# Residual chunked state-space mixers and a gated feed-forward block over token sequences

A Trainium2 kernel in Tile, and a series of changes to it. Each change is traced through the code, then its result is given.

`mixer` takes each sequence in chunks of P = 128 tokens, GC = 2 chunks to a group, inside a `tc.manual_schedule` block over TensorE, VectorE, ScalarE and GpSimd. A chunk builds decay exponents in PSUM (`decays`), exponentiates and weighs them, accumulates its output in the single bank `py`, and keeps gated rows in `hs` and the squares of the rows, taken after or before the gate as `norm_after_gate` says, in the two "sq" tiles `sqs`. The generator `tail` of a chunk is started by the next chunk, or by the closing loop for the last one. It projects `hs` through `w_out`, sums the squares into `ssq`, scales by the inverse root `rs`, adds the residual and stores the row tile. `ffn` then loads its own weights and works on tiles of the stream; the framework derives slot releases and semaphore waits from the order in which the code issues the accesses.

## The inputs

The reference program's inputs, by name, type and shape:

~~~text
L0_attn_a_x: float32 [4, 1024, 512]
L0_attn_a_in_proj_w: float32 [2192, 512]
L0_attn_a_conv_w: float32 [1152, 4]
L0_attn_a_conv_b: float32 [1152]
L0_attn_a_dt_bias: float32 [16]
L0_attn_a_A_log: float32 [16]
L0_attn_a_D: float32 [16]
L0_attn_a_norm_w: float32 [1024]
L0_attn_a_out_proj_w: float32 [512, 1024]
L0_attn_b_in_proj_w: float32 [512, 2368]
L0_attn_b_conv_w: float32 [1280, 4]
L0_attn_b_conv_b: float32 [1280]
L0_attn_b_A_log: float32 [64]
L0_attn_b_D: float32 [64]
L0_attn_b_dt_bias: float32 [64]
L0_attn_b_norm_w: float32 [1024]
L0_attn_b_out_proj_w: float32 [1024, 512]
L0_ffn_in_gamma: float32 [512]
L0_ffn_in_beta: float32 [512]
L0_ffn_agg_w: float32 [512, 512]
L0_ffn_agg_b: float32 [512]
L0_ffn_pn_gamma: float32 [512]
L0_ffn_pn_beta: float32 [512]
L0_ffn_d1_w: float32 [512, 2048]
L0_ffn_d1_b: float32 [2048]
L0_ffn_d2_w: float32 [2048, 512]
L0_ffn_d2_b: float32 [512]
L0_ffn_bc_w: float32 [512, 512]
L0_ffn_bc_b: float32 [512]
L0_ffn_gate_w: float32 [512, 512]
L0_ffn_gate_b: float32 [512]
L0_ffn_out_gamma: float32 [512]
L0_ffn_out_beta: float32 [512]
~~~

## The kernel

This version passes the check below. Parts that the changes do not touch are left out, as marked.

~~~python
from contextlib import ExitStack
import concourse.bass as bass
import concourse.tile as tile
from concourse import mybir
from concourse.masks import make_identity
from concourse._compat import with_exitstack
F32 = mybir.dt.float32
BF16 = mybir.dt.bfloat16
F16 = mybir.dt.float16
AF = mybir.ActivationFunctionType
ALU = mybir.AluOpType
PSUM = bass.MemoryType.PSUM
P = 128
GC = 2
GT = GC * P
D = 512
KD = D // P
E = 1024
KE = E // P
FF = 2048
KF = FF // P
TAPS = 4
HIST = TAPS - 1
A_MIN = -200.0
A_SCALE = 2.0**-40
A_LOG_MAX = 88.0
A_ROUND = 1.5 * 2.0**15
LO_SCALE = 2.0**10
LOG_TERMS = [0.24393907, 0.21398561, 0.28620207, 0.3999871, 0.6666668, 2.0]
MASKED = -(2.0**15)
class Mixer:
    def __init__(self, name, heads, state, c_at, mup_z, mup_conv, eps, norm_after_gate):
        self.name = name
        self.heads = heads
        self.head = E // heads
        self.state = state
        self.mup_z = mup_z
        self.mup_conv = mup_conv
        self.eps = eps
        self.norm_after_gate = norm_after_gate
        self.conv = E + 2 * state
        self.tiles = self.conv // P
        self.z0 = 0
        self.h0 = E
        self.bc0 = 2 * E
        self.dt0 = E + self.conv
        self.cols = self.dt0 + heads
        self.c_tile, self.c_part = c_at
MIX_A = Mixer("a", 16, 64, (KE, 64), 1.0, 1.0, 1e-6, True)
MIX_B = Mixer("b", 64, 128, (KE + 1, 0), 0.25, 0.5, 1e-5, False)
# ... lines 51 to 88 left out
):
    nc = tc.nc
    NB, S, _ = x.shape
    NCH = S // P
    NT = NB * NCH
    const = ctx.enter_context(tc.tile_pool(name="const", bufs=1))
    xp = ctx.enter_context(tc.tile_pool(name="xp", bufs=6, reuse_waits="tile"))
    dr = ctx.enter_context(tc.tile_pool(name="dr", bufs=1, space=bass.MemoryType.DRAM))
    wts = ctx.enter_context(tc.tile_pool(name="wts", bufs=1))
    pp = ctx.enter_context(tc.tile_pool(name="pp", bufs=2, reuse_waits="tile"))
# ... lines 99 to 101 left out
    for part in ("a", "b"):
        streams.append([dr.tile([P, D], F32, tag=f"x{part}{i}", name=f"x{part}{i}") for i in range(NT)])
    streams.append([out_rows[i] for i in range(NT)])
    def load_x(src, i, name):
        t = xp.tile([P, D], F32, tag="x", name=name)
        nc.sync.dma_start(t, src[i])
        return t
    def load_big(tag, shape, src, name, parts):
        t = wts.tile(shape, F32, tag=tag, name=name)
        v = src.rearrange("(k p) n -> p k n", p=P)
        for i, (k0, k1, n0, n1) in enumerate(parts):
            eng = nc.sync if i % 2 == 0 else nc.gpsimd
            eng.dma_start(t[:, k0:k1, n0:n1], v[:, k0:k1, n0:n1])
        return t
    first_x = [load_x(x_rows, i, f"x_first{i}") for i in range(GC)]
    ident = const.tile([P, P], F32, tag="ident", name="ident")
    make_identity(nc, ident)
    ones = const.tile([P, P], F32, tag="ones", name="ones")
    nc.vector.memset(ones, 1.0)
    le = const.tile([P, P], F32, tag="le", name="le")
    nc.gpsimd.affine_select(
        out=le, in_=ones, compare_op=ALU.is_ge, fill=0.0, base=0, pattern=[[1, P]], channel_multiplier=-1
    )
    gt = const.tile([P, P], F32, tag="gt", name="gt")
    nc.gpsimd.affine_select(
        out=gt, in_=ones, compare_op=ALU.is_gt, fill=0.0, base=0, pattern=[[-1, P]], channel_multiplier=1
    )
    later = const.tile([P, P], BF16, tag="later", name="later")
    nc.vector.tensor_scalar(later, le, 1.0, -MASKED, ALU.subtract, ALU.mult)
    ident16 = const.tile([P, P], BF16, tag="ident16", name="ident16")
    nc.vector.tensor_copy(ident16, ident)
    neg_half = const.tile([P, 1], F32, tag="neg_half", name="neg_half")
    nc.vector.memset(neg_half, -0.5)
    def rsqrt(v):
        nc.gpsimd.tensor_tensor(v, v, neg_half[: v.shape[0]], ALU.pow)
    def layer_stats(pool, src, eps, tag, name, out=None):
        n = src.shape[0]
        st = pool.tile([P, 6], F32, tag=f"st_{tag}", name=f"st_{name}")
        nc.vector.bn_stats(st[:n], src)
        mv = pool.tile([P, 2], F32, tag=f"mv_{tag}", name=f"mv_{name}") if out is None else out
        nc.vector.bn_aggr(mv[:n], st[:n])
        nc.vector.tensor_scalar_add(mv[:n, 1:2], mv[:n, 1:2], eps)
        rsqrt(mv[:n, 1:2])
        return mv[:n]
    def normalize(dst, src, mv):
        nc.vector.tensor_scalar(dst, src, mv[:, 0:1], mv[:, 1:2], ALU.subtract, ALU.mult)
    def mixer(m, in_w, conv_w, conv_b, dt_bias, A_log, Dv, norm_w, out_w, src, dst, first, stats, last_step=None):
        NH, HD, N = m.heads, m.head, m.state
        HB = 4
        HT = P // HD
        HALF = NH // 2
        CT = max(HD, 32)
        CG = P // CT
        HC = CT // HD
        HW = 2 * HC - 1
        TS = NH // 16
        HP = max(NH, 32)
        LB = 4
        SH = P // N
        SW = E // SH
        NE = 2 * NH + NH // SH
        def state_at(half):
            return (slice(half * N, half * N + N), slice(0, 512)) if SH == 2 else (slice(0, N), slice(half * 512, half * 512 + 512))
        stack = ExitStack()
        with stack:
            wk = stack.enter_context(tc.tile_pool(name=f"wk_{m.name}", bufs=1, reuse_waits="tile"))
            sm = stack.enter_context(tc.tile_pool(name=f"sm_{m.name}", bufs=2, reuse_waits="tile"))
            p_mm = stack.enter_context(tc.tile_pool(name=f"mm_{m.name}", bufs=7, space=PSUM))
            p_y = stack.enter_context(tc.tile_pool(name=f"y_{m.name}", bufs=1, space=PSUM))
            dram = stack.enter_context(tc.tile_pool(name=f"cs_{m.name}", bufs=2, space=bass.MemoryType.DRAM))
            def mm(name):
                return p_mm.tile([P, 512], F32, tag="mm", name=name)
            cuts = [(m.z0, 256), (m.bc0, m.cols), (m.h0, m.h0 + 512), (m.h0 + 512, m.bc0), (256, m.h0)]
            w_in = load_big(
                "w1", [P, KD, m.cols], in_w, f"w_in_{m.name}", [(0, KD, n0, n1) for n0, n1 in cuts]
            )
            cw = wk.tile([P, m.tiles, TAPS], F32, tag="cw", name=f"cw_{m.name}")
            nc.sync.dma_start(cw, conv_w)
            cb = wk.tile([P, m.tiles], F32, tag="cb", name=f"cb_{m.name}")
            nc.sync.dma_start(cb, conv_b)
            nw = wk.tile([P, KE], F32, tag="nw", name=f"nw_{m.name}")
            nc.sync.dma_start(nw, norm_w)
            dtb = wk.tile([P, NH], F32, tag="dtb", name=f"dtb_{m.name}")
            nc.sync.dma_start(dtb, dt_bias.partition_broadcast(P))
            Ab = wk.tile([P, NH], F32, tag="Ab", name=f"Ab_{m.name}")
            nc.sync.dma_start(Ab, A_log.partition_broadcast(P))
            Dc = wk.tile([P, KE], F32, tag="Dc", name=f"Dc_{m.name}")
            d_heads = Dv.rearrange("(e h) -> h e", h=HT)
            for h in range(HT):
                nc.sync.dma_start(
                    Dc[h * HD : (h + 1) * HD, :], d_heads[h : h + 1, :].to_broadcast([HD, KE])
                )
            w_out = load_big("w2", [P, KE, D], out_w, f"w_out_{m.name}", [(0, KE, 0, D)])
            nc.vector.tensor_scalar_mul(cw, cw, 0.5 * m.mup_conv)
            nc.vector.tensor_scalar_mul(cb, cb, 0.5)
            nc.vector.tensor_scalar_min(Ab, Ab, A_LOG_MAX)
            nc.scalar.activation(Ab, Ab, AF.Exp)
            nc.vector.tensor_scalar_mul(Ab, Ab, -A_SCALE)
            for e in range(KE):
                nc.vector.tensor_scalar_mul(w_out[:, e, :], w_out[:, e, :], nw[:, e : e + 1])
            hdts = [
                wk.tile([P, NH // HC, HW, HD], F32, tag=f"hdt{i}", name=f"hdt_{m.name}_{i}") for i in range(2)
            ]
            if HC > 1:
                for t in hdts:
                    nc.gpsimd.memset(t, 0.0)
            eye = ident.rearrange("p (r w) -> p r w", w=32)
            flags = wk.tile([P, 2 * HB + 3], F32, tag="flags", name=f"flags_{m.name}")
            for i, at in enumerate(
                [slice(2 + h + 10 * lo, 7 + h + 10 * lo, 4) for lo in (0, 1) for h in range(HB)]
                + [slice(10 * lo, 10 * lo + 2) for lo in (0, 1)]
                + [slice(20, 21)]
            ):
                nc.vector.tensor_reduce(flags[:, i : i + 1], eye[:, :, at], mybir.AxisListType.XY, ALU.add)
            heads4, first2, row20 = flags[:, :HB], flags[:, 2 * HB : 2 * HB + 1], flags[:, 2 * HB + 2 :]
            nc.vector.scalar_tensor_tensor(
                heads4, flags[:, HB : 2 * HB], 1.0 / LO_SCALE, heads4, ALU.mult, ALU.add
            )
            nc.vector.scalar_tensor_tensor(
                first2, flags[:, 2 * HB + 1 : 2 * HB + 2], 1.0 / LO_SCALE, first2, ALU.mult, ALU.add
            )
            pasts, sums = [], []
            for i in range(2):
                past = wk.tile([P, TS, P], F16, tag=f"past{i}", name=f"past_{m.name}_{i}")
                nc.vector.tensor_scalar_mul(
                    past.rearrange("p t s -> p (t s)"), first2.to_broadcast([P, TS * P]), -1.0
                )
                nc.vector.tensor_scalar(past[:, :, 64:], past[:, :, 64:], row20, None, ALU.add)
                upto = wk.tile([P, TS, HB, P], F16, tag=f"upto{i}", name=f"upto_{m.name}_{i}")
                for t in range(TS):
                    nc.vector.tensor_copy(upto[:, t], heads4.unsqueeze(2).to_broadcast([P, HB, P]))
                    nc.vector.scalar_tensor_tensor(
                        upto[:, t, :, :64],
                        row20.unsqueeze(1).to_broadcast([P, HB, 64]),
                        MASKED,
                        upto[:, t, :, :64],
                        ALU.mult,
                        ALU.add,
                    )
                pasts.append(past)
                sums.append(upto)
            sign = wk.tile([P, 1], F32, tag="sign", name=f"sign_{m.name}")
            nc.vector.memset(sign, -1.0)
            nc.vector.memset(sign[HP : 2 * HP], -LO_SCALE)
            gc = 0.5 * m.mup_z
            later_on = []
            def catch_up():
                while later_on:
                    later_on.pop(0)()
            small = []
            def large(*args, **kw):
                nc.tensor.matmul(*args, **kw)
                if small:
                    small.pop(0)()
            def finish(part):
                while any(p is part for p, _ in pending):
                    small.pop(0)()
            pending = []
            def defer(part, steps, first=False):
                runs = []
                for n, step in enumerate(steps):
                    last = n == len(steps) - 1
                    if last:
                        pending.append((part, None))
                    def run(step=step, last=last):
                        step()
                        if last:
                            pending[:] = [p for p in pending if p[0] is not part]
                    runs.append(run)
                small[:] = runs + small if first else small + runs
            class Group:
                def __init__(self, b, g):
                    self.b, self.g = b, g
                    self.tag = f"{m.name}_{b}_{g}"
                    self.xs = []
                    self.early = {}
                    for c in range(GC):
                        i = b * NCH + g * GC + c
                        self.xs.append(first[i] if i < len(first) else load_x(src, i, f"x_{self.tag}_{c}"))
                    tiles = [b * NCH + g * GC + c for c in range(GC)]
                    self.steps = [] if last_step is None else [last_step(i, x) for i, x in zip(tiles, self.xs)]
            def norm(f, prev):
                tag = f.tag
                mv = sm.tile([P, GC, 3], F32, tag="mv_x", name=f"mv_{tag}")
                def measure(c):
                    st = sm.tile([P, 6], F32, tag="st_x", name=f"st_{tag}_{c}")
                    nc.vector.bn_stats(st, f.xs[c])
                    nc.vector.bn_aggr(mv[:, c, 0:2], st)
                    nc.vector.tensor_scalar_add(mv[:, c, 1:2], mv[:, c, 1:2], 1e-5)
                    rsqrt(mv[:, c, 1:2])
# ... lines 292 to 305 left out
                for c in range(GC):
                    nc.vector.scalar_tensor_tensor(mv[:, c, 2:3], mv[:, c, 0:1], -1.0, mv[:, c, 1:2], ALU.mult, ALU.mult)
                    xn = wk.tile([P, D], F32, tag="xn", name=f"xn_{tag}_{c}", bufs=2)
# ... lines 309 to 314 left out
                xnT = f.xnT = wk.tile([P, KD, HIST + GT], F32, tag="xnT", name=f"xnT_{tag}", bufs=3)
# ... lines 316 to 319 left out
                def turn(c, k, tps={}):
                    if k == 0:
                        tps[c] = mm(f"tpx_{tag}_{c}")
                    nc.tensor.transpose(tps[c][:, k * P : (k + 1) * P], xns[c][:, k * P : (k + 1) * P], ident)
                    if k == KD - 1:
                        nc.scalar.copy(
                            xnT[:, :, HIST + c * P : HIST + (c + 1) * P], tps[c].rearrange("p (k t) -> p k t", k=KD)
                        )
                defer(xnT, [lambda c=c, k=k: turn(c, k) for c in range(GC) for k in range(KD)])
                yield
            def front(f, behind):
# ... lines 331 to 333 left out
                f.Bc = wk.tile([N, GT], F32, tag="Bc", name=f"Bc_{tag}", bufs=2)
                f.Cc = wk.tile([P, GT], F32, tag="Cc", name=f"Cc_{tag}", bufs=2)
                f.hs = []
                us = {}
                def convolve(j):
# ... lines 339 to 347 left out
                    u = us[j] = wk.tile([P, GT], F32, tag="u", name=f"u_{tag}_{j}", bufs=3)
# ... lines 349 to 355 left out
                def silu(j):
                    u = us.pop(j)
                    th = wk.tile([P, GT], F32, tag="th", name=f"th_{tag}_{j}", bufs=2)
# ... lines 359 to 369 left out
                    if j % 2 == 0:
                        f.hs.append(wk.tile([P, 2, GT], F32, tag="h", name=f"h_{tag}_{j}", bufs=8))
                    nc.vector.scalar_tensor_tensor(f.hs[-1][:, j % 2, :], th, 1.0, u, ALU.add, ALU.mult)
                v = sm.tile([P, GC, NH], F32, tag="v", name=f"v_{tag}", bufs=1)
                pds = []
                def project_dt(c, k):
                    if k == 0:
                        pds.append(mm(f"pd_{tag}_{c}"))
                    nc.tensor.matmul(
                        pds[c][:, :NH],
                        xnT[:, k, HIST + c * P : HIST + (c + 1) * P],
                        w_in[:, k, m.dt0 : m.dt0 + NH],
                        start=(k == 0),
                        stop=(k == KD - 1),
                    )
                    if k == KD - 1:
                        nc.vector.tensor_add(v[:, c, :], pds[c][:, :NH], dtb)
# ... lines 387 to 389 left out
                def gate(n):
# ... lines 391 to 403 left out
                    if q == 1:
                        tz = wk.tile([P, 512], F32, tag="t2k", name=f"tz_{tag}_{rr}", bufs=4)
                        nc.scalar.activation(tz, pz, AF.Tanh, scale=gc)
                        later_on.append(lambda: gated(pz, tz))
                def gated(pz, tz):
                    z = wk.tile([P, 2, GT], F32, tag="z", name=f"z_{tag}_{len(f.zs)}", bufs=7)
                    nc.vector.scalar_tensor_tensor(z.rearrange("p e t -> p (e t)"), tz, 1.0, pz, ALU.add, ALU.mult)
                    f.zs.append(z)
                def softplus():
                    finish(v)
                    dt = f.dt = sm.tile([P, GC, NH], F32, tag="dt", name=f"dt_{tag}")
# ... lines 415 to 417 left out
                    exu = wk.tile([P, 512], F32, tag="t2k", name=f"exu_{tag}", bufs=4)
# ... lines 419 to 434 left out
                    a = f.a = sm.tile([P, GC, NH], F32, tag="a", name=f"a_{tag}")
                    nc.vector.tensor_mul(a, dt, Ab.unsqueeze(1).to_broadcast([P, GC, NH]))
                    nc.vector.tensor_scalar(a, a, A_MIN * A_SCALE, 1.0 / A_SCALE, ALU.max, ALU.mult)
                    parts = wk.tile([P, 512], F32, tag="t2k", name=f"parts_{tag}", bufs=4)
# ... lines 439 to 456 left out
                    ncs = wk.tile([P, 512], F32, tag="t2k", name=f"ncs_{tag}", bufs=4)
                    two = wk.tile([P, 2, GT], F16, tag="two", name=f"two_{tag}")
# ... lines 459 to 461 left out
                    f.cs = dram.tile([GC, 2 * HP // 4, 2, 4, P], F16, tag="cs", name=f"csd_{tag}")
# ... lines 463 to 489 left out
            def heads_of(ap):
                return ap.rearrange("p (h d) -> p h d", d=HD)
            def over_head(ap, parts, n):
                return ap.unsqueeze(2).to_broadcast([parts, n, HD])
            def packed(t, n):
                return t[:, n, 0::2, :]
            def lay_sums(f, c):
                k = f.b * NCH + f.g * GC + c
                past, upto = pasts[k % 2], sums[k % 2]
                upto = upto.rearrange("(r w) t h l -> r w t h l", w=32)
                for i in range(2):
                    rows = f.cs[c, i * HP // 4 : (i * HP + NH) // 4].rearrange("(t r) j h l -> t r j h l", r=4)
                    for j in range(2):
                        nc.sync.dma_start(upto[:, 10 * i + j], rows[:, :, j].rearrange("t r h l -> r t h l"))
                    for r in range(4):
                        p0 = 32 * r + 10 * i + 2
                        nc.sync.dma_start(past[p0 : p0 + 2 * HB], rows[:, r].rearrange("t j h l -> (j h) t l"))
            state = {"S": None, "tail": iter(())}
            def tail(f, c, sqs):
                i = f.b * NCH + f.g * GC + c
                tag = f"{m.name}_{i}"
                cols = slice(c * P, (c + 1) * P)
                pout = mm(f"pout_{tag}")
                ssq = mm(f"ssq_{tag}")
                for e in range(KE):
                    on = dict(start=(e == 0), stop=(e == KE - 1))
                    nc.tensor.matmul(pout, f.hs[e // 2][:, e % 2, cols], w_out[:, e, :], **on)
                    nc.tensor.matmul(ssq[:, 0:1], sqs[e // 4][:, e % 4, :], ones[:, 0:1], **on)
                po = wk.tile([P, D], F32, tag="t2k", name=f"out_{tag}", bufs=4)
                rs = sm.tile([P, 1], F32, tag="rs", name=f"rs_{tag}", bufs=1)
                def leave():
                    nc.scalar.copy(po, pout)
                    nc.vector.tensor_scalar(rs, ssq[:, 0:1], 1.0 / E, m.eps, ALU.mult, ALU.add)
                    rsqrt(rs)
                later_on.append(leave)
                yield
                nc.vector.tensor_scalar_mul(rs, rs, gc)
                nc.vector.scalar_tensor_tensor(f.xs[c], po, rs, f.xs[c], ALU.mult, ALU.add)
                later_on.append(lambda: nc.scalar.dma_start(dst[i], f.xs[c]))
                layer_stats(sm, f.xs[c], 1e-5, "g", f"g{tag}", out=stats[:, i, 0:2])
                later_on.append(
                    lambda: nc.vector.scalar_tensor_tensor(
                        stats[:, i, 2:3], stats[:, i, 0:1], -1.0, stats[:, i, 1:2], ALU.mult, ALU.mult
                    )
                )
                yield
            def prologue(f, c):
# ... lines 537 to 558 left out
                def skip(half):
                    for e in range(4 * half, 4 * half + 4):
                        h = f.hs[e // 2][:, e % 2, cols]
                        nc.scalar.activation(h, h, AF.Identity, scale=Dc[:, e : e + 1])
                def sums_of(q):
# ... lines 564 to 582 left out
                    else:
                        nc.tensor.transpose(misc[:, P + NE : P + NE + N], f.Bc[:, cols], ident[:N, :N])
                        Gm = wk.tile([P, P], F32, tag="Gm", name=f"Gm_{tag}", bufs=2)
                        nc.vector.tensor_mul(Gm, misc[:, :P], le)
                        ea = sm.tile([P, NE], F32, tag="ea", name=f"ea_{tag}", bufs=2)
                        nc.scalar.activation(ea, misc[:, P : P + NE], AF.Exp)
                        Bt = wk.tile([P, N], F32, tag="Bt", name=f"Bt_{tag}", bufs=2)
# ... lines 590 to 594 left out
            def chunk(f, c, following):
                ci = f.g * GC + c
                i = f.b * NCH + ci
                tag = f"{m.name}_{i}"
                cols = slice(c * P, (c + 1) * P)
                begin, end = ci == 0, ci == NCH - 1
                hs, zs, a, Bc, Cc = f.hs, f.zs, f.a, f.Bc, f.Cc
                past, upto = pasts[i % 2], sums[i % 2]
                last = state["tail"]
                hdt = hdts[i % 2]
                finish(f)
                Gm, ea, Bt = f.early[c]
                el, er, et = ea[:, :NH], ea[:, NH : 2 * NH], ea[:, 2 * NH :]
                if c + 1 < GC:
                    defer(f, prologue(f, c + 1))
                def decays(t):
                    sg = [mm(f"seg_{tag}_{t}_{r}").rearrange("p (h l) -> p h l", h=HB) for r in range(4)]
                    for r in range(4):
                        for q in range(2):
                            at = slice(64 * q, 64 * q + 64)
                            nc.tensor.matmul(
                                sg[r][at, :, at],
                                ident16[at, at],
                                later[at, at].unsqueeze(1).to_broadcast([64, HB, 64]),
                                start=True,
                                stop=False,
                                skip_group_check=True,
                            )
                    for r in range(4):
                        rows = slice(32 * r, 32 * r + 21)
                        nc.tensor.matmul(
                            sg[r], past[rows, t, :], upto[rows, t], start=False, stop=True, skip_group_check=True
                        )
                    Ls = []
                    for r0 in (0, 2):
                        L = wk.tile([P, 2, HB, P], F32, tag="L", name=f"L_{tag}_{t}_{r0}", bufs=LB)
                        for r in range(2):
                            nc.scalar.activation(L[:, r], sg[r0 + r], AF.Exp)
                        Ls.append(L)
                    return Ls
                def weigh(Ls):
                    for L in Ls:
                        Lr = L.rearrange("p r h l -> p (r h) l")
                        nc.vector.tensor_mul(Lr, Lr, Gm.unsqueeze(1).to_broadcast([P, 2 * HB, P]))
                def inner(t, Ls, half, py, started):
                    for n in range(2 * HB):
                        if CG == 4:
                            u, cg = divmod(n, CG)
                            e, r, hq = 2 * t + half, cg // 2, cg % 2 * 2 + u
                        else:
                            r, hq = divmod(n, HB)
                            e, cg, u = 4 * half + 2 * r + hq // 2, hq % 2, 0
                        h = e * HT + cg * HC + u
                        nc.tensor.matmul(
                            py[cg * CT : (cg + 1) * CT, e % 4, :],
                            hdt[:, h // HC, u : u + HC, :],
                            Ls[half][:, r, hq, :],
                            start=not started[cg],
                            stop=False,
                            skip_group_check=True,
                        )
                        started[cg] = True
                tmps = []
                def from_state():
# ... lines 659 to 664 left out
                    for half, po in enumerate(pos):
                        tmp = wk.tile([P, 512], F32, tag="yo", name=f"yo_{tag}_{half}", bufs=2)
# ... lines 667 to 670 left out
                def open_y(half):
                    py = p_y.tile([P, 4, P], F32, tag="y", name=f"py_{tag}_{half}")
                    if not begin:
                        for q in range(4):
                            nc.tensor.matmul(
                                py[:, q, :],
                                tmps[half][:, q * P : (q + 1) * P],
                                ident,
                                start=(q == 0),
                                stop=False,
                                skip_group_check=True,
                            )
                    return py, [not begin] * CG
                sqs = []
                def close_y(half, py):
                    sq = wk.tile([P, 4, P], F32, tag="sq", name=f"sq_{tag}_{half}", bufs=2)
                    for r in range(2):
# ... lines 688 to 690 left out
                        if not m.norm_after_gate:
                            nc.scalar.activation(sr, yh, AF.Square)
                        nc.gpsimd.tensor_mul(yh, yh, zs[half * 2 + r][:, :, cols])
                        if m.norm_after_gate:
                            later_on.append(
# ... lines 696 to 698 left out
                def to_state():
# ... lines 700 to 702 left out
                    for q in range(2 // SH):
                        pst = mm(f"pst_{tag}_{q}")
                        for half in range(q, q + SH):
                            rows, hsl = state_at(half)
                            nc.tensor.matmul(
                                pst[rows],
                                Bt,
                                hdr[:, half * 512 : half * 512 + 512],
                                start=True,
                                stop=True,
                                skip_group_check=True,
                            )
                        if begin:
                            nc.vector.tensor_copy(Sp[:, hsl], pst)
                        else:
                            nc.vector.tensor_add(Sp[:, hsl], Sp[:, hsl], pst)
                    state["S"] = Sp
                L0 = decays(0)
                next(last, None)
                if not begin:
                    from_state()
                if not end:
                    hdr = wk.tile([P, E], F32, tag="hdr", name=f"hdr_{tag}")
                    nc.gpsimd.tensor_mul(
                        hdr.rearrange("p (n u d) -> p n u d", u=HC, d=HD),
                        packed(hdt, slice(0, NH // HC)),
                        er.rearrange("p (n u) -> p n u", u=HC).unsqueeze(3).to_broadcast([P, NH // HC, HC, HD]),
                    )
                    if begin:
                        Sp = wk.tile([P, SW], F32, tag="S", name=f"S_{tag}")
                    else:
                        Sp = state["S"]
                        nc.gpsimd.tensor_mul(heads_of(Sp), heads_of(Sp), over_head(et, P, NH // SH))
                yield 2.0
                weigh(L0)
                if CG == 4:
# ... lines 739 to 760 left out
                    for half in range(2):
                        inner(3, L3, half, py, on)
                    close_y(1, py)
                else:
                    next(last, None)
                    yield 2.5
                    to_state()
                    yield 2.0
                    for half in range(2):
                        py, on = open_y(half)
                        inner(0, L0, half, py, on)
                        close_y(half, py)
                        yield 3.8
                if following is not None:
                    lay_sums(*following)
                state["tail"] = tail(f, c, sqs)
                yield 2.4
            groups = [(b, g) for b in range(NB) for g in range(NCH // GC)]
            with tc.manual_schedule(
                engines={
                    mybir.EngineType.PE,
                    mybir.EngineType.DVE,
                    mybir.EngineType.Activation,
                    mybir.EngineType.Pool,
                }
            ):
# ... lines 787 to 792 left out
                for n in range(len(groups)):
# ... lines 794 to 798 left out
                    for c in range(GC):
                        following = (f, c + 1) if c + 1 < GC else (None if ahead is None else (ahead, 0))
                        for us in chunk(f, c, following):
                            due += us
# ... lines 803 to 813 left out
                for _ in state["tail"]:
                    catch_up()
    def ffn(r, src, dst, stats):
        CG = P // 32
        KQ = KF // CG
        stack = ExitStack()
        with stack:
            wk = stack.enter_context(tc.tile_pool(name=f"wk_f{r}", bufs=1, reuse_waits="tile"))
            sm = stack.enter_context(tc.tile_pool(name=f"sm_f{r}", bufs=4, reuse_waits="tile"))
            sgs = [dr.tile([P, D], F32, tag=f"sg{i}", name=f"sgd_{r}_{i}") for i in range(NT)] if dst is None else None
            p_tp = stack.enter_context(tc.tile_pool(name=f"tp_f{r}", bufs=2, space=PSUM))
            p_g = stack.enter_context(tc.tile_pool(name=f"g_f{r}", bufs=2, space=PSUM))
            p_t = stack.enter_context(tc.tile_pool(name=f"t_f{r}", bufs=2, space=PSUM))
            p_c = stack.enter_context(tc.tile_pool(name=f"c_f{r}", bufs=2, space=PSUM))
            def row(src, tag, parts=P, pool=wk):
                t = pool.tile([parts, D], F32, tag=tag, name=f"{tag}_{r}", bufs=1)
                nc.gpsimd.dma_start(t, src.partition_broadcast(parts))
                return t
            def col(src, tag, n):
                t = wk.tile([P, n], F32, tag=tag, name=f"{tag}_{r}")
                nc.sync.dma_start(t, src)
                return t
            d2_rows = d2_w.rearrange("(s r) n -> s r n", s=2)
            w_d2b = wk.tile([P, KF // 2, D], F32, tag="d2b_w", name=f"d2b_w_{r}")
            w_agg = wk.tile([P, KD, D], F32, tag="aggbc", name=f"agg_{r}")
            gw = wk.tile([P, KD, D], F32, tag="gw", name=f"gw_{r}")
            nc.gpsimd.dma_start(gw, gate_w.rearrange("(k p) n -> p k n", p=P))
            gb = row(gate_b, "gb")
            ing, inb = col(in_gamma, "ing", KD), col(in_beta, "inb", KD)
            agb, d2b = row(agg_b, "agb", NB), row(d2_b, "d2b", NB)
            png, pnb = col(pn_gamma, "png", KD), col(pn_beta, "pnb", KD)
            d1b = col(d1_b, "d1b", KF)
            nc.sync.dma_start(w_agg, agg_w.rearrange("(k p) n -> p k n", p=P))
            w_d1 = load_big("w1", [P, KD, FF], d1_w, f"d1_{r}", [(0, KD, q * D, (q + 1) * D) for q in range(FF // D)])
            w_d2 = [load_big("w2", [P, KF // 2, D], d2_rows[0], f"d2a_{r}", [(0, KE, 0, D)])]
            nc.gpsimd.dma_start(w_d2b, d2_rows[1].rearrange("(k p) n -> p k n", p=P))
            w_d2.append(w_d2b)
            gam, bet, bcb = row(out_gamma, "gam", pool=pp), row(out_beta, "bet", pool=pp), row(bc_b, "bcb", NB)
            def spread(ap):
                return ap.unsqueeze(2).to_broadcast([P, ap.shape[1], NB])
            def zero_columns(tag, n):
                t = wk.tile([P, n, 32], F32, tag=tag, name=f"{tag}_{r}")
                nc.gpsimd.memset(t, 0.0)
                return t
            tnT = zero_columns("tnT", KD)
            hT = zero_columns("hT", KF)
            sums = wk.tile([P, NB], F32, tag="sums", name=f"sums_{r}")
            nc.vector.tensor_copy(sums, ident[:, 0:NB])
            for g in range(1, CG):
                nc.vector.tensor_add(sums, sums, ident[:, 32 * g : 32 * g + NB])
            def to_columns(src, n, name):
                tp = p_c.tile([P, 512], F32, tag="c", name=name)
                for k in range(n):
                    nc.tensor.transpose(
                        tp[:, k * NB : (k + 1) * NB], src[:, k * P : (k + 1) * P], ident[:NB, :NB]
                    )
                return tp[:, : n * NB].rearrange("p (k b) -> p k b", k=n)
            def bank(name):
                return p_t.tile([P, D], F32, tag="t", name=name)
            def split_project(src, weight, name):
                ps = bank(name)
                n = len(weight)
                for k in range(n // CG):
                    for g in range(CG):
                        kk = g * (n // CG) + k
                        nc.tensor.matmul(
                            ps[32 * g : 32 * (g + 1), :],
                            src[:, kk, :],
                            weight[kk],
                            start=(k == 0),
                            stop=(k == n // CG - 1),
                        )
                rows = wk.tile([P, D], F32, tag="rows", name=f"rows_{name}", bufs=2)
                nc.scalar.copy(rows, ps)
                ps = bank(f"sum_{name}")
                nc.tensor.matmul(ps[:NB], sums, rows, start=True, stop=True)
                return ps[:NB]
            xl = wk.tile([NB, D], F32, tag="row", name=f"xl_{r}")
            for b in range(NB):
                nc.sync.dma_start(xl[b : b + 1, :], src[b * NCH + NCH - 1][P - 1 : P, :])
            for n, eps in enumerate((1e-5, 1e-6)):
                normalize(xl, xl, layer_stats(sm, xl, eps, "l", f"l{n}_{r}"))
            tx = tnT[:, :, :NB]
            nc.vector.tensor_mul(tx, to_columns(xl, KD, f"tpl_{r}"), spread(ing))
            nc.vector.tensor_add(tx, tx, spread(inb))
            th = wk.tile([NB, D], F32, tag="thought", name=f"thought_{r}")
            nc.vector.tensor_add(
                th, split_project(tnT, [w_agg[:, k, :] for k in range(KD)], f"agg_ps_{r}"), agb
            )
            for s in range(4):
                tag = f"{r}_{s}"
                tn = wk.tile([NB, D], F32, tag="row", name=f"tn_{tag}")
# ... lines 906 to 918 left out
                hr = wk.tile([P, D], F32, tag="rows", name=f"hr_{tag}", bufs=2)
                nc.scalar.copy(hr, ps)
                tp = p_c.tile([P, 512], F32, tag="c", name=f"tph_{tag}")
# ... lines 922 to 933 left out
            def gate(i):
                tag = f"{r}_{i}"
                xi = load_x(src, i, f"x_f{tag}")
                xn = wk.tile([P, D], F32, tag="xn", name=f"xn_f{tag}", bufs=3)
                nc.scalar.activation(xn, xi, AF.Identity, bias=stats[:, i, 2:3], scale=stats[:, i, 1:2])
                tp = p_tp.tile([P, 512], F32, tag="tp", name=f"tpg_{tag}")
                for k in range(KD):
                    nc.tensor.transpose(tp[:, k * P : (k + 1) * P], xn[:, k * P : (k + 1) * P], ident)
                xnT = wk.tile([P, KD, P], F32, tag="xnT", name=f"xnT_f{tag}", bufs=2)
                nc.scalar.copy(xnT.rearrange("p k t -> p (k t)"), tp)
                ps = p_g.tile([P, 512], F32, tag="g", name=f"g_ps_{tag}")
                for k in range(KD):
                    nc.tensor.matmul(ps, xnT[:, k, :], gw[:, k, :], start=(k == 0), stop=(k == KD - 1))
                sg = wk.tile([P, D], F32, tag="sg", name=f"sg_{tag}", bufs=NT if sgs is None else 3)
# ... lines 948 to 955 left out
            w_bc = wk.tile([P, KD, D], F32, tag="aggbc", name=f"bc_{r}")
            nc.sync.dma_start(w_bc, bc_w.rearrange("(k p) n -> p k n", p=P))
            nc.vector.tensor_scalar_mul(bcb, bcb, 0.5)
            thT = wk.tile([P, KD, NB], F32, tag="thT", name=f"thT_{r}")
# ... lines 960 to 963 left out
            hb = wk.tile([NB, D], F32, tag="row", name=f"hb_{r}")
            nc.vector.scalar_tensor_tensor(hb, ps[:NB], 0.5, bcb, ALU.mult, ALU.add)
            hbd = dr.tile([NB, D], F32, tag="hb", name=f"hbd_{r}")
            nc.sync.dma_start(hbd, hb)
            hbc = {}
            def last_step(i, xi):
# ... lines 970 to 972 left out
                if b not in hbc:
                    hbc[b] = pp.tile([P, D], F32, tag="hbc", name=f"hbc_{r}_{b}")
                    nc.sync.dma_start(hbc[b], hbd[b].partition_broadcast(P))
                if sgs is not None:
                    sg = pp.tile([P, D], F32, tag="sgl", name=f"sgl_{tag}")
                    nc.sync.dma_start(sg, sgs[i])
                def steps():
                    nc.vector.scalar_tensor_tensor(sg, sg, 1.0, hbc[b], ALU.add, ALU.mult)
                    if dst is None:
                        o = pp.tile([P, D], F32, tag="o", name=f"o_{tag}", bufs=1)
                    else:
                        o = wk.tile([P, D], F32, tag="xn", name=f"o_{tag}", bufs=3)
# ... lines 985 to 1004 left out
    stats = [pp.tile([P, NT, 3], F32, tag="stats", name=f"stats_{r}") for r in range(2)]
# ... lines 1006 to 1009 left out
def _columns(v):
    return v.reshape(-1, P).T
def _taps(w):
    return w.reshape(-1, P, TAPS).transpose(1, 0, 2)
_A, _B, _F = "L0_attn_a_", "L0_attn_b_", "L0_ffn_"
_INS = [
# ... lines 1016 to 1049 left out
def kernel(**inputs):
# ... lines 1051 to 1055 left out
    for name, lay in _INS:
# ... lines 1057 to 1059 left out
        args.append(nc.dram_tensor(f"in_{name}", a.shape, mybir.dt.from_np(a.dtype), kind="ExternalInput").ap())
    shape = inputs[_A + "x"].shape
    args.append(nc.dram_tensor("out_0", shape, F32, kind="ExternalOutput").ap())
# ... lines 1063 to 1067 left out
~~~

## The check

Each version is built for the chip and then run in the instruction-level simulator with its race detector on. The run must end, and the outputs must be finite and agree with the reference within bounds. A version can fail by a data race (a PSUM bank conflict among them), a semaphore race, a deadlock, NaN or inf, wrong values, a read of memory that it has not written, or a refusal by the build. The simulator fills memory that was never written with NaN and refuses most reads of bytes that still belong to an earlier tile. Tile gives a tile its slot at its first write; tiles of one tag take their slots in the order in which the code first writes them, while other ready work may be reordered; a deadlock over slots is found when the kernel is built.

## Change 1, to the kernel above

~~~diff
--- before.py
+++ after.py
@@ -514,7 +514,10 @@
                 for e in range(KE):
                     on = dict(start=(e == 0), stop=(e == KE - 1))
                     nc.tensor.matmul(pout, f.hs[e // 2][:, e % 2, cols], w_out[:, e, :], **on)
-                    nc.tensor.matmul(ssq[:, 0:1], sqs[e // 4][:, e % 4, :], ones[:, 0:1], **on)
+                    if e >= KE - 2:
+                        nc.tensor.matmul(
+                            ssq[:, 0:1], sqs[0][:, e - KE + 2, :], ones[:, 0:1], start=(e == KE - 2), stop=(e == KE - 1)
+                        )
                 po = wk.tile([P, D], F32, tag="t2k", name=f"out_{tag}", bufs=4)
                 rs = sm.tile([P, 1], F32, tag="rs", name=f"rs_{tag}", bufs=1)
                 def leave():
@@ -678,6 +681,7 @@
                                 ident,
                                 start=(q == 0),
                                 stop=False,
+                                is_transpose=True,
                                 skip_group_check=True,
                             )
                     return py, [not begin] * CG
@@ -717,6 +721,7 @@
                         else:
                             nc.vector.tensor_add(Sp[:, hsl], Sp[:, hsl], pst)
                     state["S"] = Sp
+                state.pop("fold", lambda: None)()
                 L0 = decays(0)
                 next(last, None)
                 if not begin:
@@ -773,6 +778,10 @@
                         yield 3.8
                 if following is not None:
                     lay_sums(*following)
+                def fold():
+                    nc.vector.tensor_add(sqs[0], sqs[0], sqs[1])
+                    nc.vector.tensor_add(sqs[0][:, :2], sqs[0][:, :2], sqs[0][:, 2:])
+                state["fold"] = fold
                 state["tail"] = tail(f, c, sqs)
                 yield 2.4
             groups = [(b, g) for b in range(NB) for g in range(NCH // GC)]
~~~

The change folds the eight squared slices in `sqs` into two with a deferred `fold`, has `tail` sum only those two into `ssq`, and marks the `open_y` matmuls with `is_transpose=True`. Two things are to be checked: whether the `inner` matmuls still accumulate onto what the transposes leave in `py`, and whether `fold` runs for every chunk before that chunk's `ssq` matmuls.

`tmps[half]` and `py` are F32, and `py` with 4 x 128 floats fills one 2 KiB bank. Of the four transposes only `q == 0` carries `start`; each writes its own 128 columns. The Trainium skill's page "PSUM — Partial Sum Buffer" says that an fp32 transpose sets the written-bits of its outputs; it is 1- and 2-byte transposes that never accumulate. `open_y` returns `[not begin] * CG`, so `inner` uses `start=False` there and adds onto the transposed values. This place holds.

`chunk` stores its closure in `state["fold"]` before `yield 2.4`. The key is new in this diff, whose only call is `state.pop("fold", lambda: None)()`. There a chunk runs its predecessor's fold, and `next(last, None)` then issues the predecessor's `ssq` matmuls. Over NT chunks the first pop finds nothing, so NT - 1 folds run.

The last chunk has no successor. `for _ in state["tail"]:` drives its `tail` on an unfolded `sqs[0]`, and `ssq` sums slices 0 and 1: 256 of E = 1024 channels. `rs` comes out too large, and the final chunk of the last sequence is wrong.

Verdict: it gives wrong values.

Result: the version gave wrong values.

~~~text
output 0 (4, 1024, 512): relative error 9.254e-02 (under 2e-2 is asked for); farthest at (3, 964, 357): 12.760437965393066 for 4.007676124572754
~~~

## Change 2, to the kernel above

This one passes the check and is taken as given; a later change starts from it.

~~~diff
--- before.py
+++ after.py
@@ -175,16 +175,17 @@
             w_in = load_big(
                 "w1", [P, KD, m.cols], in_w, f"w_in_{m.name}", [(0, KD, n0, n1) for n0, n1 in cuts]
             )
+            q = nc.scalar if first else nc.sync
+            Ab = wk.tile([P, NH], F32, tag="Ab", name=f"Ab_{m.name}")
+            q.dma_start(Ab, A_log.partition_broadcast(P))
             cw = wk.tile([P, m.tiles, TAPS], F32, tag="cw", name=f"cw_{m.name}")
-            nc.sync.dma_start(cw, conv_w)
+            q.dma_start(cw, conv_w)
             cb = wk.tile([P, m.tiles], F32, tag="cb", name=f"cb_{m.name}")
-            nc.sync.dma_start(cb, conv_b)
+            q.dma_start(cb, conv_b)
+            dtb = wk.tile([P, NH], F32, tag="dtb", name=f"dtb_{m.name}")
+            q.dma_start(dtb, dt_bias.partition_broadcast(P))
             nw = wk.tile([P, KE], F32, tag="nw", name=f"nw_{m.name}")
             nc.sync.dma_start(nw, norm_w)
-            dtb = wk.tile([P, NH], F32, tag="dtb", name=f"dtb_{m.name}")
-            nc.sync.dma_start(dtb, dt_bias.partition_broadcast(P))
-            Ab = wk.tile([P, NH], F32, tag="Ab", name=f"Ab_{m.name}")
-            nc.sync.dma_start(Ab, A_log.partition_broadcast(P))
             Dc = wk.tile([P, KE], F32, tag="Dc", name=f"Dc_{m.name}")
             d_heads = Dv.rearrange("(e h) -> h e", h=HT)
             for h in range(HT):
@@ -514,7 +515,10 @@
                 for e in range(KE):
                     on = dict(start=(e == 0), stop=(e == KE - 1))
                     nc.tensor.matmul(pout, f.hs[e // 2][:, e % 2, cols], w_out[:, e, :], **on)
-                    nc.tensor.matmul(ssq[:, 0:1], sqs[e // 4][:, e % 4, :], ones[:, 0:1], **on)
+                    if e >= KE - 2:
+                        nc.tensor.matmul(
+                            ssq[:, 0:1], sqs[0][:, e - KE + 2, :], ones[:, 0:1], start=(e == KE - 2), stop=(e == KE - 1)
+                        )
                 po = wk.tile([P, D], F32, tag="t2k", name=f"out_{tag}", bufs=4)
                 rs = sm.tile([P, 1], F32, tag="rs", name=f"rs_{tag}", bufs=1)
                 def leave():
@@ -717,6 +721,7 @@
                         else:
                             nc.vector.tensor_add(Sp[:, hsl], Sp[:, hsl], pst)
                     state["S"] = Sp
+                state.pop("fold", lambda: None)()
                 L0 = decays(0)
                 next(last, None)
                 if not begin:
@@ -773,6 +778,10 @@
                         yield 3.8
                 if following is not None:
                     lay_sums(*following)
+                def fold():
+                    nc.vector.tensor_add(sqs[0], sqs[0], sqs[1])
+                    nc.vector.tensor_add(sqs[0][:, :2], sqs[0][:, :2], sqs[0][:, 2:])
+                state["fold"] = fold
                 state["tail"] = tail(f, c, sqs)
                 yield 2.4
             groups = [(b, g) for b in range(NB) for g in range(NCH // GC)]
@@ -811,6 +820,7 @@
                             catch_up()
                     for _ in pieces:
                         catch_up()
+                state.pop("fold")()
                 for _ in state["tail"]:
                     catch_up()
     def ffn(r, src, dst, stats):
@@ -833,18 +843,24 @@
                 t = wk.tile([P, n], F32, tag=tag, name=f"{tag}_{r}")
                 nc.sync.dma_start(t, src)
                 return t
+            v_d1 = d1_w.rearrange("(k p) n -> p k n", p=P)
+            w_d1 = wts.tile([P, KD, FF], F32, tag="w1", name=f"d1_{r}")
+            for n0 in range(0, FF, FF // 2):
+                nc.sync.dma_start(w_d1[:, :, n0 : n0 + FF // 2], v_d1[:, :, n0 : n0 + FF // 2])
+            gw = wk.tile([P, KD, D], F32, tag="gw", name=f"gw_{r}")
+            nc.gpsimd.dma_start(gw, gate_w.rearrange("(k p) n -> p k n", p=P))
+            xl = wk.tile([NB, D], F32, tag="row", name=f"xl_{r}")
+            for b in range(NB):
+                nc.sync.dma_start(xl[b : b + 1, :], src[b * NCH + NCH - 1][P - 1 : P, :])
+            w_agg = wk.tile([P, KD, D], F32, tag="aggbc", name=f"agg_{r}")
+            nc.sync.dma_start(w_agg, agg_w.rearrange("(k p) n -> p k n", p=P))
+            gb = row(gate_b, "gb")
+            agb, d2b = row(agg_b, "agb", NB), row(d2_b, "d2b", NB)
+            ing, inb = col(in_gamma, "ing", KD), col(in_beta, "inb", KD)
+            png, pnb = col(pn_gamma, "png", KD), col(pn_beta, "pnb", KD)
+            d1b = col(d1_b, "d1b", KF)
             d2_rows = d2_w.rearrange("(s r) n -> s r n", s=2)
             w_d2b = wk.tile([P, KF // 2, D], F32, tag="d2b_w", name=f"d2b_w_{r}")
-            w_agg = wk.tile([P, KD, D], F32, tag="aggbc", name=f"agg_{r}")
-            gw = wk.tile([P, KD, D], F32, tag="gw", name=f"gw_{r}")
-            nc.gpsimd.dma_start(gw, gate_w.rearrange("(k p) n -> p k n", p=P))
-            gb = row(gate_b, "gb")
-            ing, inb = col(in_gamma, "ing", KD), col(in_beta, "inb", KD)
-            agb, d2b = row(agg_b, "agb", NB), row(d2_b, "d2b", NB)
-            png, pnb = col(pn_gamma, "png", KD), col(pn_beta, "pnb", KD)
-            d1b = col(d1_b, "d1b", KF)
-            nc.sync.dma_start(w_agg, agg_w.rearrange("(k p) n -> p k n", p=P))
-            w_d1 = load_big("w1", [P, KD, FF], d1_w, f"d1_{r}", [(0, KD, q * D, (q + 1) * D) for q in range(FF // D)])
             w_d2 = [load_big("w2", [P, KF // 2, D], d2_rows[0], f"d2a_{r}", [(0, KE, 0, D)])]
             nc.gpsimd.dma_start(w_d2b, d2_rows[1].rearrange("(k p) n -> p k n", p=P))
             w_d2.append(w_d2b)
~~~

## Change 3, on top of change 2

~~~diff
--- before.py
+++ after.py
@@ -904,9 +904,6 @@
                 ps = bank(f"sum_{name}")
                 nc.tensor.matmul(ps[:NB], sums, rows, start=True, stop=True)
                 return ps[:NB]
-            xl = wk.tile([NB, D], F32, tag="row", name=f"xl_{r}")
-            for b in range(NB):
-                nc.sync.dma_start(xl[b : b + 1, :], src[b * NCH + NCH - 1][P - 1 : P, :])
             for n, eps in enumerate((1e-5, 1e-6)):
                 normalize(xl, xl, layer_stats(sm, xl, eps, "l", f"l{n}_{r}"))
             tx = tnT[:, :, :NB]
~~~

The change removes the later allocation and loads of `xl` in `ffn`, so that `normalize` uses the `xl` loaded near the top. Two things are to be checked: whether the early DMAs into `xl` read `src` rows that `tail` or `last_step` has finished writing, and whether `xl` keeps the "row" slot until its last read.

The early DMAs read row `P - 1` of `src[b * NCH + NCH - 1]` for each `b`. In a mixer, `tail` queues `nc.scalar.dma_start(dst[i], f.xs[c])` in `later_on`, and the closing `for _ in state["tail"]:` calls `catch_up()` after each yield, so that store is issued before `mixer` returns. Between the early load and the removed one, `ffn` issues only parameter loads, the memsets of `tnT` and `hT`, and the copy and additions into `sums`. None of these writes `src`. The early load therefore names the same bytes behind the same writes, and the tracked dependency makes it wait for them.

`xl` is the first tile of tag "row", with one slot. The helper `row` passes tags such as "gb" and "agb", and "rows" is a different tag. The accessors of `xl` are its NB DMAs, two rounds of `layer_stats` and `normalize`, and KD = 4 transposes in `to_columns`. The next tile of the tag, `tn`, is first written after these in the code and waits for the release. No accessor of `xl` needs a later "row" tile.

Verdict: it passes the check.

Result: the version passed the check.

## Change 4, to the kernel above

~~~diff
--- before.py
+++ after.py
@@ -514,7 +514,10 @@
                 for e in range(KE):
                     on = dict(start=(e == 0), stop=(e == KE - 1))
                     nc.tensor.matmul(pout, f.hs[e // 2][:, e % 2, cols], w_out[:, e, :], **on)
-                    nc.tensor.matmul(ssq[:, 0:1], sqs[e // 4][:, e % 4, :], ones[:, 0:1], **on)
+                    if e >= KE - 2:
+                        nc.tensor.matmul(
+                            ssq[:, 0:1], sqs[0][:, e - KE + 2, :], ones[:, 0:1], start=(e == KE - 2), stop=(e == KE - 1)
+                        )
                 po = wk.tile([P, D], F32, tag="t2k", name=f"out_{tag}", bufs=4)
                 rs = sm.tile([P, 1], F32, tag="rs", name=f"rs_{tag}", bufs=1)
                 def leave():
@@ -678,6 +681,7 @@
                                 ident,
                                 start=(q == 0),
                                 stop=False,
+                                is_transpose=True,
                                 skip_group_check=True,
                             )
                     return py, [not begin] * CG
@@ -773,6 +777,10 @@
                         yield 3.8
                 if following is not None:
                     lay_sums(*following)
+                def fold():
+                    nc.vector.tensor_add(sqs[0], sqs[0], sqs[1])
+                    nc.vector.tensor_add(sqs[0][:, :2], sqs[0][:, :2], sqs[0][:, 2:])
+                state["fold"] = fold
                 state["tail"] = tail(f, c, sqs)
                 yield 2.4
             groups = [(b, g) for b in range(NB) for g in range(NCH // GC)]
@@ -811,6 +819,7 @@
                             catch_up()
                     for _ in pieces:
                         catch_up()
+                state.pop("fold")()
                 for _ in state["tail"]:
                     catch_up()
     def ffn(r, src, dst, stats):
~~~

The change makes `tail` sum two slices of `sqs[0]` into `ssq`, adds a `fold` that is popped after the group loop, and marks the `open_y` matmuls with `is_transpose=True`. Two things are to be checked: whether each chunk's `fold` has run when its `ssq` matmuls read `sqs[0]`, and whether the transposes leave `py` in a state onto which `inner` accumulates.

`state["fold"] = fold` replaces whatever closure the key held. The key is new in this diff, and its only call is `state.pop("fold")()`, placed after the loop over `groups`. Of the NT closures stored, NT - 1 are overwritten uncalled and only the last chunk's runs.

Every later chunk meanwhile calls `next(last, None)` after `decays(0)`, which issues its predecessor's `ssq` matmuls. These find `sqs[0]` as `close_y` left it, and e = 6 and 7 select slices 0 and 1. That is 2 of KE = 8 slices, or 256 of 1024 channels, while `leave` still multiplies by `1.0 / E`. The mean square is too small, `rs` is too large, and `f.xs[c]` receives a wrong residual from the first chunk on.

The transposes are not at fault. Source and `py` are F32, and the Trainium skill's page "PSUM — Partial Sum Buffer" reports that an fp32 transpose sets the written-bits of its outputs. Only `q == 0` clears the bank, so `inner` with `start=False` adds onto all four column blocks.

Verdict: it gives wrong values.

Result: the version gave wrong values.

~~~text
output 0 (4, 1024, 512): relative error 5.560e-01 (under 2e-2 is asked for); farthest at (0, 528, 126): -34.79585266113281 for -5.634124755859375
~~~

## Change 5, to the kernel above

~~~diff
--- before.py
+++ after.py
@@ -514,7 +514,10 @@
                 for e in range(KE):
                     on = dict(start=(e == 0), stop=(e == KE - 1))
                     nc.tensor.matmul(pout, f.hs[e // 2][:, e % 2, cols], w_out[:, e, :], **on)
-                    nc.tensor.matmul(ssq[:, 0:1], sqs[e // 4][:, e % 4, :], ones[:, 0:1], **on)
+                    if e >= KE - 2:
+                        nc.tensor.matmul(
+                            ssq[:, 0:1], sqs[0][:, e - KE + 2, :], ones[:, 0:1], start=(e == KE - 2), stop=(e == KE - 1)
+                        )
                 po = wk.tile([P, D], F32, tag="t2k", name=f"out_{tag}", bufs=4)
                 rs = sm.tile([P, 1], F32, tag="rs", name=f"rs_{tag}", bufs=1)
                 def leave():
~~~

The change cuts the `ssq` matmuls in `tail` from eight to two, which read the first two slices of `sqs[0]` in the last two iterations over `e`. Two things are to be checked: whether the new `start` and `stop` flags bracket one complete accumulation in `ssq`, and whether those two slices together carry the squares of all `KE` tiles.

`ssq` receives matmuls at e = 6 with `start=True` and at e = 7 with `stop=True`, both into column 0. `ssq` and `pout` are separate [P, 512] F32 tiles of `p_mm`, that is 2 KiB or one bank each. The Trainium skill's page "PSUM — Partial Sum Buffer" states that a starting matmul clears written-bits only in its own bank. The late start thus leaves the open sum in `pout` alone, and the two products form one complete accumulation. The flags hold.

The removed line indexed `sqs[e // 4][:, e % 4, :]`: eight slices of 128 channels, four in each tile. The new index `e - KE + 2` gives 0 and 1 in `sqs[0]`. The diff adds no instruction that combines slices, so these two carry only the squares of e = 0 and e = 1.

`ssq` therefore holds 256 of E = 1024 channels. `leave` multiplies it by `1.0 / E` and takes the inverse root, which is too large; equal slices and a small `m.eps` would double it. `rs` then scales `po` into `f.xs[c]`, so every chunk of both mixers gets a wrong residual.

Verdict: it gives wrong values.

Result: the version gave wrong values.

~~~text
output 0 (4, 1024, 512): relative error 5.634e-01 (under 2e-2 is asked for); farthest at (0, 528, 126): -34.79585266113281 for -5.634124755859375
~~~

## Change 6, to the kernel above

~~~diff
--- before.py
+++ after.py
@@ -5,7 +5,6 @@
 from concourse.masks import make_identity
 from concourse._compat import with_exitstack
 F32 = mybir.dt.float32
-BF16 = mybir.dt.bfloat16
 F16 = mybir.dt.float16
 AF = mybir.ActivationFunctionType
 ALU = mybir.AluOpType
@@ -27,7 +26,6 @@
 A_ROUND = 1.5 * 2.0**15
 LO_SCALE = 2.0**10
 LOG_TERMS = [0.24393907, 0.21398561, 0.28620207, 0.3999871, 0.6666668, 2.0]
-MASKED = -(2.0**15)
 class Mixer:
     def __init__(self, name, heads, state, c_at, mup_z, mup_conv, eps, norm_after_gate):
         self.name = name
@@ -126,10 +124,6 @@
     nc.gpsimd.affine_select(
         out=gt, in_=ones, compare_op=ALU.is_gt, fill=0.0, base=0, pattern=[[-1, P]], channel_multiplier=1
     )
-    later = const.tile([P, P], BF16, tag="later", name="later")
-    nc.vector.tensor_scalar(later, le, 1.0, -MASKED, ALU.subtract, ALU.mult)
-    ident16 = const.tile([P, P], BF16, tag="ident16", name="ident16")
-    nc.vector.tensor_copy(ident16, ident)
     neg_half = const.tile([P, 1], F32, tag="neg_half", name="neg_half")
     nc.vector.memset(neg_half, -0.5)
     def rsqrt(v):
@@ -206,19 +200,18 @@
                 for t in hdts:
                     nc.gpsimd.memset(t, 0.0)
             eye = ident.rearrange("p (r w) -> p r w", w=32)
-            flags = wk.tile([P, 2 * HB + 3], F32, tag="flags", name=f"flags_{m.name}")
+            flags = wk.tile([P, 2 * HB + 2], F32, tag="flags", name=f"flags_{m.name}")
             for i, at in enumerate(
                 [slice(2 + h + 10 * lo, 7 + h + 10 * lo, 4) for lo in (0, 1) for h in range(HB)]
                 + [slice(10 * lo, 10 * lo + 2) for lo in (0, 1)]
-                + [slice(20, 21)]
             ):
                 nc.vector.tensor_reduce(flags[:, i : i + 1], eye[:, :, at], mybir.AxisListType.XY, ALU.add)
-            heads4, first2, row20 = flags[:, :HB], flags[:, 2 * HB : 2 * HB + 1], flags[:, 2 * HB + 2 :]
+            heads4, first2 = flags[:, :HB], flags[:, 2 * HB : 2 * HB + 1]
             nc.vector.scalar_tensor_tensor(
                 heads4, flags[:, HB : 2 * HB], 1.0 / LO_SCALE, heads4, ALU.mult, ALU.add
             )
             nc.vector.scalar_tensor_tensor(
-                first2, flags[:, 2 * HB + 1 : 2 * HB + 2], 1.0 / LO_SCALE, first2, ALU.mult, ALU.add
+                first2, flags[:, 2 * HB + 1 :], 1.0 / LO_SCALE, first2, ALU.mult, ALU.add
             )
             pasts, sums = [], []
             for i in range(2):
@@ -226,18 +219,9 @@
                 nc.vector.tensor_scalar_mul(
                     past.rearrange("p t s -> p (t s)"), first2.to_broadcast([P, TS * P]), -1.0
                 )
-                nc.vector.tensor_scalar(past[:, :, 64:], past[:, :, 64:], row20, None, ALU.add)
                 upto = wk.tile([P, TS, HB, P], F16, tag=f"upto{i}", name=f"upto_{m.name}_{i}")
                 for t in range(TS):
                     nc.vector.tensor_copy(upto[:, t], heads4.unsqueeze(2).to_broadcast([P, HB, P]))
-                    nc.vector.scalar_tensor_tensor(
-                        upto[:, t, :, :64],
-                        row20.unsqueeze(1).to_broadcast([P, HB, 64]),
-                        MASKED,
-                        upto[:, t, :, :64],
-                        ALU.mult,
-                        ALU.add,
-                    )
                 pasts.append(past)
                 sums.append(upto)
             sign = wk.tile([P, 1], F32, tag="sign", name=f"sign_{m.name}")
@@ -610,21 +594,8 @@
                 def decays(t):
                     sg = [mm(f"seg_{tag}_{t}_{r}").rearrange("p (h l) -> p h l", h=HB) for r in range(4)]
                     for r in range(4):
-                        for q in range(2):
-                            at = slice(64 * q, 64 * q + 64)
-                            nc.tensor.matmul(
-                                sg[r][at, :, at],
-                                ident16[at, at],
-                                later[at, at].unsqueeze(1).to_broadcast([64, HB, 64]),
-                                start=True,
-                                stop=False,
-                                skip_group_check=True,
-                            )
-                    for r in range(4):
-                        rows = slice(32 * r, 32 * r + 21)
-                        nc.tensor.matmul(
-                            sg[r], past[rows, t, :], upto[rows, t], start=False, stop=True, skip_group_check=True
-                        )
+                        rows = slice(32 * r, 32 * r + 20)
+                        nc.tensor.matmul(sg[r], past[rows, t, :], upto[rows, t], start=True, stop=True)
                     Ls = []
                     for r0 in (0, 2):
                         L = wk.tile([P, 2, HB, P], F32, tag="L", name=f"L_{tag}_{t}_{r0}", bufs=LB)
@@ -635,7 +606,9 @@
                 def weigh(Ls):
                     for L in Ls:
                         Lr = L.rearrange("p r h l -> p (r h) l")
-                        nc.vector.tensor_mul(Lr, Lr, Gm.unsqueeze(1).to_broadcast([P, 2 * HB, P]))
+                        nc.vector.scalar_tensor_tensor(
+                            Lr, Lr, 1.0, Gm.unsqueeze(1).to_broadcast([P, 2 * HB, P]), ALU.min, ALU.mult
+                        )
                 def inner(t, Ls, half, py, started):
                     for n in range(2 * HB):
                         if CG == 4:
~~~

The change removes the `later`, `ident16` and `row20` masking from `decays`, leaving one matmul per bank, and clamps `L` to 1.0 in `weigh` before multiplying by `Gm`. Two things are to be checked: whether the 20 remaining rows of `past` and `upto` give every needed exponent in `sg`, and whether `ALU.min` makes every unmasked value of `L` finite before `Gm` zeroes it.

In each 32-row group, rows 0, 1, 10 and 11 pair the constants of `first2` in `past` with the sums that `lay_sums` loads into `upto[:, 10 * i + j]`. Rows 2 to 9 and 12 to 19 pair the selectors of `heads4` in `upto` with the eight rows loaded at `p0 = 32 * r + 10 * i + 2` in `past`. These 20 rows form the difference of two running sums; row 20 carried only mask. One `start=True` matmul writes the whole bank, so the first place holds.

`decays` applies `AF.Exp` to `sg` before `weigh` runs. The clamp on `a` lets each token reach `A_MIN` = -200.0. At the 8,128 positions per head that `le` zeroes, source after target, the exponent is a negated sum of `a`: positive, and up to 127 * 200 = 25,400. The removed -2**15 outweighed this. fp32 overflows above 88.7, and one token at -200 gives exp(200).

So `Exp` writes inf into `L` in `decays(0)`. `ALU.min` comes after it; min(inf, 1.0) is 1.0 and `Gm` gives 0, so the product itself would be finite, but the check fails inf.

Verdict: it produces NaN or inf.

Result: the version produced NaN or inf.

~~~text
NonfiniteError: dt.float32@seg_a_0_0_0_565_set:[[512, 128], [1, 512]]_acted has 32512 nonfinite elements, 49.609375%
~~~

## Change 7, to the kernel above

~~~diff
--- before.py
+++ after.py
@@ -206,7 +206,7 @@
                 for t in hdts:
                     nc.gpsimd.memset(t, 0.0)
             eye = ident.rearrange("p (r w) -> p r w", w=32)
-            flags = wk.tile([P, 2 * HB + 3], F32, tag="flags", name=f"flags_{m.name}")
+            flags = wk.tile([P, 2 * HB + 5], F32, tag="flags", name=f"flags_{m.name}")
             for i, at in enumerate(
                 [slice(2 + h + 10 * lo, 7 + h + 10 * lo, 4) for lo in (0, 1) for h in range(HB)]
                 + [slice(10 * lo, 10 * lo + 2) for lo in (0, 1)]
@@ -220,24 +220,23 @@
             nc.vector.scalar_tensor_tensor(
                 first2, flags[:, 2 * HB + 1 : 2 * HB + 2], 1.0 / LO_SCALE, first2, ALU.mult, ALU.add
             )
+            steps = [(slice(0, 64), slice(64, P)), (slice(0, 32), slice(32, 64)), (slice(64, 96), slice(96, P))]
+            steps = [(flags[:, 2 * HB + 2 + n : 2 * HB + 3 + n], *at) for n, at in enumerate(steps)]
             pasts, sums = [], []
             for i in range(2):
                 past = wk.tile([P, TS, P], F16, tag=f"past{i}", name=f"past_{m.name}_{i}")
                 nc.vector.tensor_scalar_mul(
                     past.rearrange("p t s -> p (t s)"), first2.to_broadcast([P, TS * P]), -1.0
                 )
-                nc.vector.tensor_scalar(past[:, :, 64:], past[:, :, 64:], row20, None, ALU.add)
+                for on, _, s in steps:
+                    nc.vector.tensor_scalar(past[:, :, s], past[:, :, s], on, None, ALU.add)
                 upto = wk.tile([P, TS, HB, P], F16, tag=f"upto{i}", name=f"upto_{m.name}_{i}")
                 for t in range(TS):
                     nc.vector.tensor_copy(upto[:, t], heads4.unsqueeze(2).to_broadcast([P, HB, P]))
-                    nc.vector.scalar_tensor_tensor(
-                        upto[:, t, :, :64],
-                        row20.unsqueeze(1).to_broadcast([P, HB, 64]),
-                        MASKED,
-                        upto[:, t, :, :64],
-                        ALU.mult,
-                        ALU.add,
-                    )
+                    for on, l, _ in steps:
+                        to = upto[:, t, :, l]
+                        spread = on.unsqueeze(1).to_broadcast([P, HB, l.stop - l.start])
+                        nc.vector.scalar_tensor_tensor(to, spread, MASKED, to, ALU.mult, ALU.add)
                 pasts.append(past)
                 sums.append(upto)
             sign = wk.tile([P, 1], F32, tag="sign", name=f"sign_{m.name}")
@@ -610,12 +609,12 @@
                 def decays(t):
                     sg = [mm(f"seg_{tag}_{t}_{r}").rearrange("p (h l) -> p h l", h=HB) for r in range(4)]
                     for r in range(4):
-                        for q in range(2):
-                            at = slice(64 * q, 64 * q + 64)
+                        for q in range(4):
+                            at = slice(32 * q, 32 * q + 32)
                             nc.tensor.matmul(
                                 sg[r][at, :, at],
                                 ident16[at, at],
-                                later[at, at].unsqueeze(1).to_broadcast([64, HB, 64]),
+                                later[at, at].unsqueeze(1).to_broadcast([32, HB, 32]),
                                 start=True,
                                 stop=False,
                                 skip_group_check=True,
~~~

The change narrows the diagonal mask matmuls in `decays` to 32-wide blocks, and has three `flags` columns in `steps` mask the remaining areas through `past` and `upto`. Two things are to be checked: whether every `flags` column that `steps` reads has been written, and whether the rows that `decays` contracts carry a `MASKED` term for each position to be masked outside the diagonal blocks.

The `enumerate` list holds 2 * HB = 8 slices, then two, then the unchanged `[slice(20, 21)]`. That makes 11 entries, so `tensor_reduce` writes columns 0 to 10 of `flags`. The tile now has 2 * HB + 5 = 13 columns, and `steps` takes columns 10, 11 and 12 through `2 * HB + 2 + n`. The two `scalar_tensor_tensor` calls that follow write only `heads4` and `first2`, columns 0 to 3 and 8. Columns 11 and 12 have no writer.

In the first trip of `for i in range(2)`, the step n = 0 adds column 10 to `past`. The step n = 1 hands column 11 to `nc.vector.tensor_scalar(past[:, :, s], past[:, :, s], on, None, ALU.add)`, a read of `flags` bytes never written. On a chip, stale bytes would enter `past`.

There is a second fault. `decays` still contracts `slice(32 * r, 32 * r + 21)`, rows 0 to 20, and only row 20 is a mask row, for l below 64 and s from 64. The two 32-wide off-diagonal areas have no mask row of their own. `decays` runs after this setup, so the unwritten column is met first.

Verdict: it reads memory that it has not written, or goes out of bounds.

Result: the version read memory that it had not written, or went out of bounds.

~~~text
RuntimeError: Attempt to read data for sbuf tensor flags_a_206 (id: 27) accessed memory that's uninitialized
~~~
